# A change to a kernel

A Trainium2 kernel in raw Bass. Each change is traced through the code before it is run; then its result is given, and at the end why.

## The kernel

This version passes the check below. Parts that the changes do not touch are left out, as marked.

~~~python
from contextlib import ExitStack
import numpy as np
import concourse.bass as bass
from concourse import mybir
F32 = mybir.dt.float32
F16 = mybir.dt.float16
I32 = mybir.dt.int32
I8 = mybir.dt.int8
ALU = mybir.AluOpType
ACT = mybir.ActivationFunctionType
AX = mybir.AxisListType
ALL_MAX = bass.bass_isa.ReduceOp.max
P = 128
QUAD = 32
BANK = 512
# ... lines 16 to 52 left out
assert all(hi + lo == step for hi, lo, step in zip(EARLY_HI, EARLY_LO, EARLY_STEPS))
class Count:
    def __init__(self, sem):
        self.sem, self.base, self.off = sem, 0, 0
# ... lines 57 to 63 left out
def layer(nc, x, wq, bq, wk, bk, wv, bv, w1, w2, w3, out):
    TOK, E = x.shape[-2:]
    FF = w1.shape[0]
    HD = QUAD
    HEADS = E // HD
    C = E // P
    T = TOK // P
    SB = TOK // BANK
    ST_BLOCK = BANK // P
    FT = FF // P
    REST = FF - FT * P
    NB = E // BLOCK
    HALVES = E // BANK
    GROUP = 2
# ... lines 78 to 81 left out
    with ExitStack() as whole:
        def sem(name):
            return whole.enter_context(nc.semaphore(name))
        def keep(name, shape, dt=F32):
            return whole.enter_context(nc.sbuf_tensor(name, shape, dt))
        bank = whole.enter_context(nc.psum_tensor("bank", [P, 8, BANK], F32))
# ... lines 88 to 131 left out
def attention(nc, g):
    C, T, E, NB, FT, REST, HEADS, HD, ST_BLOCK = (g[k] for k in "C T E NB FT REST HEADS HD ST_BLOCK".split())
    bank, ident, sem = g["bank"], g["ident"], g["sem"]
# ... lines 135 to 143 left out
    with ExitStack() as mine:
        def sb(name, shape, dt=F32):
            return mine.enter_context(nc.sbuf_tensor(name, shape, dt))
        wT_hi = sb("wT_hi", [P, 3, C, E], F16)
        wT_lo = sb("wT_lo", [P, 3, C, E], F16)
# ... lines 149 to 156 left out
        with nc.sbuf_tensor("w_raw0", [P, C, E], F32) as w_raw0:
# ... lines 158 to 160 left out
        xT_hi = sb("xT_hi", [P, 2, C, P], F16)
        xT_lo = sb("xT_lo", [P, 2, C, P], F16)
# ... lines 163 to 193 left out
        def moments(dve, rows, part, mv, ve, ready):
            for h in range(2):
                last = nc.vector.bn_stats(part[:, h], rows[:, h * BANK:(h + 1) * BANK])
            seq.mark(last)
# ... lines 198 to 212 left out
        def turn(rows, done, to=TURN):
            for h in range(2):
                for c in range(4 * h, 4 * h + 4):
                    last = nc.tensor.transpose(bank[:, to + h, (c % 4) * P:(c % 4 + 1) * P], rows[:, c * P:(c + 1) * P], ident[:])
                last.then_inc(done, 1)
        def split_hi(act, n, hi, turned, hi_done, at=TURN):
            for h in range(2):
                act.wait_ge(turned, 2 * n + h + 1)
                nc.scalar.activation(hi[:, 4 * h:4 * h + 4].rearrange("p c s -> p (c s)"), bank[:, at + h],
                                     ACT.Copy, scale=X_SCALE).then_inc(hi_done, 1)
        def split_lo(dve, n, lo, hi, hi_done, lo_done, at=TURN):
# ... lines 224 to 229 left out
        PAIRS = C // 2
        PART = C // LOADS
# ... lines 232 to 238 left out
        def pair_of(n):
            g, i = divmod(n, PAIRS)
            m, half = divmod(g, 2)
            return g, m, (slice(None), m, slice(2 * i, 2 * i + 2), slice(half * BANK, half * BANK + BANK))
        def pair_banks(n):
            return bank[:, n % SLOTS * 2:n % SLOTS * 2 + 2]
        with (nc.sbuf_tensor("w_raw1", [P, C, E], F32) as w_raw1, nc.sbuf_tensor("w_raw2", [P, C, E], F32) as w_raw2,
# ... lines 246 to 249 left out
            def part_of(g, j):
                return w_raw[g // 2][:, (g % 2 * GROUP_PARTS + j) * PART:(g % 2 * GROUP_PARTS + j + 1) * PART].rearrange("p t d -> p (t d)")
# ... lines 252 to 254 left out
            def _(sp):
                for m in range(3):
                    rows = w_qkv[m].rearrange("(t p) d -> p t d", p=P)
                    for k in range(LOADS):
                        part = slice(k * PART, (k + 1) * PART)
# ... lines 260 to 263 left out
                for m in range(3):
                    sp.dma_start(bias[:, m], b_qkv[m].rearrange("(o n) -> o n", o=1).to_broadcast([P, E])).then_inc(bias_in, 16)
# ... lines 266 to 282 left out
            def _(dve):
                def look(g):
                    for j in BY_VECTOR[g]:
                        wait_part(dve, g, j)
                        nc.vector.tensor_reduce(part_max[:, g, j:j + 1], part_of(g, j), AX.X, ALU.max,
# ... lines 288 to 314 left out
                for n in range(GROUPS * PAIRS):
                    g, m, dst = pair_of(n)
# ... lines 317 to 320 left out
                    nc.vector.scalar_tensor_tensor(wT_lo[dst], pair_banks(n), w_scale[:, g:g + 1], wT_hi[dst],
# ... lines 322 to 338 left out
            def _(act):
                def look(at):
# ... lines 341 to 344 left out
                    nc.scalar.activation(w_abs[:], part_of(g, j), ACT.Abs, accum_out=part_max[:, g, j:j + 1]).then_inc(w_summed, 1)
                looked = 0
                for n in range(GROUPS * PAIRS):
                    g, m, dst = pair_of(n)
# ... lines 349 to 354 left out
                    nc.scalar.activation(wT_hi[dst], pair_banks(n), ACT.Copy, scale=w_scale[:, g:g + 1]).then_inc(w_hi_done, 1)
                split_hi(act, 0, xT_hi[:, 0], x_turned, x_hi_done, X_TURN)
            @block.tensor
            def _(pe):
                def square_lo(n):
                    _, m, (_, _, cs, cols) = pair_of(n)
                    for c in range(cs.start, cs.stop):
                        for at in range(cols.start, cols.stop, P):
                            lo = wT_lo[:, m, c, at:at + P]
                            end = n == GROUPS * PAIRS - 1 and c + 1 == cs.stop and at + P == cols.stop
# ... lines 365 to 375 left out
                for n in range(GROUPS * PAIRS):
# ... lines 377 to 380 left out
                    for c in range(2):
                        for j in range(GROUP_PARTS):
                            if i == 0 and c == 0:
                                wait_part(pe, g, j)
                            last = nc.tensor.transpose(pair_banks(n)[:, c, j * P:(j + 1) * P],
                                                       w_raw[m][:, g % 2 * GROUP_PARTS + j, (2 * i + c) * P:(2 * i + c + 1) * P], ident[:])
                    last.then_inc(w_turned, 1)
# ... lines 388 to 407 left out
        x2_hi = sb("x2_hi", [P, C, P], F16)
        x2_lo = sb("x2_lo", [P, C, P], F16)
# ... lines 410 to 450 left out
        quadrants = [slice(a * QUAD, (a + 1) * QUAD) for a in range(P // QUAD)]
# ... lines 452 to 467 left out
        assert FT == 2 + 3 * LOOP + 1 and REST
        def looks(n, u, it):
# ... lines 470 to 476 left out
            return [(j // 3, j % 3, j, P if j < 3 * FT else REST, (j + 1 - first) % 2, (5, 4)[(j + 1 - first) % 2] * LOOP + 3 + (j - first) // 2 + 1, 1)
                    for j in range(first, first + 6)] if n == T - 2 else []
        def sync(sp, feed):
            def load_ff(tile, m, j, rows, slot, times, behind):
# ... lines 481 to 486 left out
                else:
                    sp.dma_start(ff_raw[:, slot, 0:C * rows].rearrange("p (t h) -> p t h", t=C),
# ... lines 489 to 575 left out
        def vector(dve, feed):
            def evacuate(n, u, it, m, h):
                i = 2 * m + h
                cols = slice(h * BANK, (h + 1) * BANK)
# ... lines 580 to 584 left out
                nc.vector.scalar_tensor_tensor(qkv[:, m % 2, cols], bank[:, (6 * u + i) % PROJ_RING], un_scale[:, i:i + 1],
                                               bias[:, m, cols], ALU.mult, ALU.add).then_inc(evacuated, 1)
            def look_at(tile, m, j, rows, slot, times, behind):
                dve.wait_ge(ff_in[slot], 16 * times)
                if m < 2:
                    part, blocks = slice(0, rows), NB
                else:
                    part, blocks = slice(0, P), C * rows // BLOCK
# ... lines 593 to 598 left out
            def step(n, u, it, project=True, normalize=True, attend=True, end=True, feed=None):
# ... lines 600 to 663 left out
                if it is not None:
                    assert seq.off == MARKS
                    if u == 1:
                        seq.at(before_loop + LOOP * 2 * MARKS)
            def weigh(n):
                dve.wait_ge(context_done, n + 1)
                seq.wait(dve)
                nc.vector.tensor_tensor(probs[:], context, inv_sum[:].unsqueeze(2).to_broadcast([P, QUAD, HD]),
# ... lines 672 to 683 left out
            def center(n):
# ... lines 685 to 687 left out
                nc.vector.tensor_tensor(probs[:], scores, row_max[:].unsqueeze(2).to_broadcast([P, QUAD, HEADS]),
# ... lines 689 to 738 left out
        def scalar(act, feed):
            def place(diag, compact, done):
                for rows in quadrants:
                    last = nc.scalar.activation(diag[rows, :, rows], compact[rows].rearrange("p (t h) -> p t h", h=HEADS), ACT.Copy)
                last.then_inc(done, 1)
# ... lines 744 to 786 left out
        def tensor(pe, feed_program):
            def project_one(n, u, it, m, with_lo, between=None, late=False):
                for h in range(2):
                    i = 2 * m + h
                    to = bank[:, (6 * u + i) % PROJ_RING]
                    cols = slice(h * BANK, (h + 1) * BANK)
# ... lines 793 to 795 left out
                    for c in range(C):
                        passes.append((xT_hi[:, u, c], wT_hi[:, m, c, cols]))
                        if with_lo:
                            passes.append((xT_hi[:, u, c], wT_lo[:, m, c, cols]))
                        passes.append((xT_lo[:, u, c], wT_hi[:, m, c, cols]))
# ... lines 801 to 809 left out
            def step(n, u, it, project=True, normalize=True, attend=True, end=True, feed=None,
                         with_lo=False):
                def score(first, last):
                    score_part(n, end, first, last)
                def mix(first, last):
                    mix_part(n, first, last)
# ... lines 816 to 833 left out
            def score_part(n, end, first, last):
# ... lines 835 to 839 left out
                for t in range(first, last):
                    ins = nc.tensor.matmul(scores[:, t], q_diag[:, t], kT[:, t], start=True, stop=True)
                if last == QUAD:
                    ins.then_inc(scores_done, 1)
            def mix_part(n, first, last):
# ... lines 845 to 847 left out
                for t in range(first, last):
                    ins = nc.tensor.matmul(context[:, t], p_diag[:, t], vT[:, t], start=True, stop=True)
                if last == QUAD:
# ... lines 851 to 854 left out
            def tail(feed):
                def score(first, last):
                    score_part(T, True, first, last)
                def mix(first, last):
                    mix_part(T, first, last)
# ... lines 860 to 886 left out
def feed_forward(nc, g):
    C, T, E, NB, FT, REST, SB, HALVES, GROUP, ST_BLOCK = (g[k] for k in "C T E NB FT REST SB HALVES GROUP ST_BLOCK".split())
    bank, ident, sem = g["bank"], g["ident"], g["sem"]
# ... lines 890 to 898 left out
    ROUNDS = (FT + 1) // GROUP
    UNIT = ((0, 0), (1, 0), (0, 1), (1, 1), (2, 0), (2, 1), (0, 2), (1, 2), (0, 3))
# ... lines 901 to 903 left out
    with ExitStack() as mine:
# ... lines 905 to 907 left out
        w12T_hi = sb("w12T_hi", [P, 2, 2, C, P], F16)
        w12T_lo = sb("w12T_lo", [P, 2, 2, C, P], F16)
        w3T_hi = sb("w3T_hi", [P, 2, E], F16)
        w3T_lo = sb("w3T_lo", [P, 2, E], F16)
        hT_hi = sb("hT_hi", [P, 2, SB * BANK], F16)
        hidden = sb("hidden", [P, 2, BANK])
        hT_lo = sb("hT_lo", [P, 2, SB * BANK], F16)
        signs = sb("signs", [P, SIGN_RING, E], I8)
        w_nat = sb("w_nat", [P, SLOTS, E])
        half = sb("half", [P, 2, E], F16)
        step_part = sb("step_part", [P, E])
        x2T_hi = sb("x2T_hi", [P, T, C, P], F16)
        x2T_lo = sb("x2T_lo", [P, T, C, P], F16)
        acc = sb("acc", [P, T, E])
        EARLY = 2
        ASIDE = 7
        AHEAD_OF_TURN = 2
        early_slots = [part[:].rearrange("p g (k e) -> p (g k) e", e=E)[:, i]
                       for part in (w3T_hi, w3T_lo, hT_hi, hT_lo) for i in range(part.shape[1] * part.shape[2] // E)]
        early_diag = [part[:, 1].rearrange("p m c s -> p (m c) s") for part in (w12T_hi, w12T_lo)]
        assert len(early_slots) == EARLY_SLOTS
        spare = g["ff_raw"][:, 0]
        squares = spare[:, 0:(FT + 1) * 2 * NB].rearrange("p (t m b) -> p t m b", m=2, b=NB)
        norms = spare[:, (FT + 1) * 2 * NB:][:, 0:(FT + 1) * 2].rearrange("p (t m) -> p t m", m=2)
        norm_prod = spare[:, (FT + 1) * 2 * (NB + 1):][:, 0:FT + 1]
        seq = Count(sem("scale_seq"))
        inv_ready = sem("inv_ready")
        ff_max = sem("ff_max")
        ff_max_all = sem("ff_max_all")
        ff_floor = sem("ff_floor")
        ff_root = sem("ff_root")
        scaled = sem("scaled")
        x2_in = [sem(f"x2_in{b}") for b in range(SB)]
        acc_in = [sem(f"acc_in{b}") for b in range(SB)]
        w_in = [sem(f"ffw_in{i}") for i in range(SLOTS)]
        divided = sem("divided")
        held = sem("held3")
        sign_set = sem("sign_set")
        sign_used = sem("sign_used")
        rounded = sem("rounded")
        stepped = sem("stepped")
        diag_made = sem("diag_made")
        early_sign = sem("early_sign")
        early_over = sem("early_over")
        early_used = sem("early_used")
        step_added = sem("step_added")
        half_hi_done = sem("half_hi_done")
        half_lo_done = sem("half_lo_done")
        w_ready = sem("ffw_ready")
        gate_done = sem("gate_done")
        up_done = sem("up_done")
        silu_done = sem("silu_done")
        hidden_done = [sem("hidden_done0"), sem("hidden_done1")]
        h_hi_done = sem("h_hi_done")
        h_lo_done = [sem("h_lo_done0"), sem("h_lo_done1")]
        down_read = [sem("down_read0"), sem("down_read1")]
        down_done = [sem("down_done0"), sem("down_done1")]
        summed = sem("summed")
        stored = sem("stored")
        def down_bank(st, h):
            return bank[:, DOWN_SETS[st % 3][h]]
        def rows_of(m, size):
            return (size, E) if m < 2 else (P, C * size)
        def per_block(table, r, v, size):
            m, ahead = UNIT[v]
            rows, cols = rows_of(m, size)
            if size == P:
                part = table[:].rearrange("p t m b -> p (t m b)")[:, bass.ds((r * 2 + ahead) * (3 * NB) + m * NB, NB)]
            else:
                part = table[0:rows, r * 2 + ahead, m, 0:NB] if m < 2 else table[:, r * 2 + ahead, m, 0::P // size]
            return part.unsqueeze(2).to_broadcast([rows, cols // BLOCK, BLOCK])
        def rounds(eng, body):
            body(0, FULL, opening=True)
            with eng.Fori(1, ROUNDS - 2) as r:
                body(r, FULL)
            body(ROUNDS - 2, (P, P, P, REST))
            body(ROUNDS - 1, (P, REST, 0, 0))
        def size_of(v, sizes):
            return sizes[UNIT[v][1]] if v < len(UNIT) else 0
        def steps_of(w, sizes):
            steps = [divmod(at, STEPS) for at in range(STEP_STARTS[w], STEP_STARTS[w + 1])]
            return [(AHEAD + v, k) for v, k in steps if size_of(AHEAD + v, sizes)]
        FULL = (P, P, P, P)
        first_units = [[(v, k) for k in range(STEPS)] for v in range(AHEAD)]
        def portion(steps, i, n):
            return steps[i * len(steps) // n:(i + 1) * len(steps) // n]
        def ring(v, k):
            return (STEPS * v + k) % SIGN_RING
        def free_slot(eng, v, k):
            at = v * LEVELS + k
            if at >= EARLY_SLOTS:
# ... lines 999 to 1004 stand in the diff
            if m < 2 or size == P:
                return tensor[0:rows, slot]
            return tensor[:, slot].rearrange("p (t h) -> p t h", t=C)[:, :, 0:size]
        def codes_of(v, size):
            m, _ = UNIT[v]
            rows, cols = rows_of(m, size)
            if m < 2 or size == P:
                return w_nat[0:rows, v % SLOTS]
            return w_nat[:, v % SLOTS, 0:cols].rearrange("p (t h) -> p t h", t=C)
        def sync(sp):
            def load(r, v, size):
                m, ahead = UNIT[v]
                rows, cols = rows_of(m, size)
                unit, slot = r * 6 + v, v % SLOTS
                first = (r * 2 + ahead) * P
                if v >= SLOTS:
                    sp.wait_ge(half_lo_done, unit - SLOTS + 1)
                    sp.sem_inc(held, 1)
                if m < 2:
                    sp.dma_start(w_nat[0:rows, slot], (w1, w2)[m][bass.ds(first, rows), :]).then_inc(w_in[slot], 16)
                else:
                    sp.dma_start(w_nat[:, slot, 0:cols].rearrange("p (t h) -> p t h", t=C),
                                 w3.rearrange("(t p) h -> p t h", p=P)[:, :, bass.ds(first, size)]).then_inc(w_in[slot], 16)
            def turn(r, v, size, halves=(0, 1)):
                m, ahead = UNIT[v]
                rows, par, unit = rows_of(m, size)[0], ahead % 2, r * 6 + v
                if m < 2:
                    if v >= AHEAD:
                        sp.wait_ge(hidden_done[1], (r * 2 + ahead - 2) * 2 + 3)
                        sp.sem_inc(held, 1)
                    first = size if m == 1 and size < P else 0
                    to = [w[:, par, 0 if first else m, :, first:first + size] for w in (w12T_hi, w12T_lo)]
                else:
                    for h in range(HALVES):
                        sp.wait_ge(down_read[h], r * T + 3)
                        sp.sem_inc(held, 1)
                    to = [w[:, par].rearrange("p (c s) -> p c s", s=P) for w in (w3T_hi, w3T_lo)]
                for i in halves:
                    sp.wait_ge((half_hi_done, half_lo_done)[i], unit + 1)
                    sp.sem_inc(held, 1)
                    sp.dma_start_transpose(to[i], half[0:rows, i]).then_inc(w_ready, 16)
            def body(r, sizes, opening=False):
                for w in range(WINDOWS):
                    v = AHEAD + 1 + w
                    if opening and w == 0:
                        turn(r, AHEAD - 1, P)
                        load_acc(0, 1)
                        continue
                    if w + 1 < WINDOWS and size_of(v, sizes):
                        load(r, v, size_of(v, sizes))
# ... lines 1055 to 1060 left out
                    if opening and w == 2:
                        load_acc(3, SB)
            def load_acc(first, last):
                sp.wait_ge(g["x1_out"], 16 * T)
                sp.wait_ge(g["x2_out"], 32 * (T + 1))
                for b in range(first, last):
                    tiles = slice(b * ST_BLOCK, (b + 1) * ST_BLOCK)
                    sp.dma_start(acc[:, tiles], x1_dram.rearrange("(t p) e -> p t e", p=P)[:, tiles]).then_inc(acc_in[b], 16)
            def load_tokens(b):
                tiles = slice(b * ST_BLOCK, (b + 1) * ST_BLOCK)
                for part, dram in ((x2T_hi, x2_hi_dram), (x2T_lo, x2_lo_dram)):
                    sp.dma_start(part[:, tiles].rearrange("p t c s -> p t (c s)"),
                                 dram.rearrange("(t p) f -> p t f", p=P)[:, tiles]).then_inc(x2_in[b], 16)
# ... lines 1074 to 1085 left out
            yield
            for b in range(2, SB - 1):
                load_tokens(b)
            yield
            turn(0, 1, P)
            yield
            load(0, 4, P)
            yield
            load_tokens(SB - 1)
            rounds(sp, body)
            for st in range(T):
                sp.wait_ge(down_read[0], (ROUNDS - 1) * T + st + 4)
                sp.wait_ge(summed, (ROUNDS - 1) * T + st + 1 + 2)
                sp.dma_start(out_dram[st * P:(st + 1) * P, :], acc[:, st]).then_inc(stored, 16)
            sp.wait_ge(stored, 16 * T)
        def gpsimd(pool):
            def divide(r, v, size):
                m, _ = UNIT[v]
                rows, cols = rows_of(m, size)
                slot = v % SLOTS
                pool.wait_ge(w_in[slot], (r * (6 // SLOTS) + v // SLOTS + 1) * 16)
                part = w_nat[0:rows, slot, 0:cols].rearrange("p (b e) -> p b e", e=BLOCK)
                nc.gpsimd.tensor_tensor(part, part, per_block(inv_absmax, r, v, size), ALU.mult).then_inc(divided, 1)
            def step_apart(r, v, size):
                rows, cols = rows_of(UNIT[v][0], size)
                unit, slot = r * 6 + v, v % SLOTS
                pool.wait_ge(divided, unit + 1)
                if v > EARLY:
                    pool.wait_ge(rounded, unit + 1)
                else:
                    pool.wait_ge(sign_used, SIGN_RING + unit * STEPS + ASIDE + 1)
                pool.sem_inc(held, 1)
                nc.gpsimd.tensor_scalar(step_part[0:rows, 0:cols], w_nat[0:rows, slot, 0:cols], float(BOUNDS[APART]),
                                        2 * HALF_STEP[APART], ALU.is_gt, ALU.mult).then_inc(stepped, 1)
            def times_absmax(r, v, size):
                rows, cols = rows_of(UNIT[v][0], size)
                unit, slot = r * 6 + v, v % SLOTS
                pool.wait_ge(sign_used, (unit + 1) * STEPS + SIGN_RING)
                pool.wait_ge(stepped, unit + 1)
                nc.gpsimd.tensor_tensor(w_nat[0:rows, slot, 0:cols], w_nat[0:rows, slot, 0:cols], step_part[0:rows, 0:cols],
                                        ALU.add).then_inc(step_added, 1)
                pool.wait_ge(step_added, unit + 1)
                part = w_nat[0:rows, v % SLOTS, 0:cols].rearrange("p (b e) -> p b e", e=BLOCK)
                nc.gpsimd.tensor_tensor(part, part, per_block(absmax, r, v, size), ALU.mult).then_inc(rounded, 1)
            def low_half(r, v, size):
                pool.wait_ge(half_hi_done, r * 6 + v + 1)
                nc.gpsimd.tensor_tensor(part_of(half, v, size, 1), codes_of(v, size), part_of(half, v, size, 0),
                                        ALU.subtract).then_inc(half_lo_done, 1)
            def hidden_lo(r, p, sb_, rows):
# ... lines 1135 to 1141 stand in the diff
                pool.wait_ge(down_read[1], r * T + st + 4)
                nc.gpsimd.tensor_tensor(acc[:, st, BANK:], acc[:, st, BANK:], hidden[:, st % 2], ALU.add).then_inc(summed, 1)
            def body(r, sizes, opening=False):
                for w in range(WINDOWS):
                    v = AHEAD + w
                    if w < 4 and size_of(v + 1, sizes):
                        divide(r, v + 1, size_of(v + 1, sizes))
                    if w < 4 and size_of(v - 1, sizes):
                        low_half(r, v - 1, size_of(v - 1, sizes))
                    if w < 4:
                        hidden_lo(r, w // 2, w % 2 * 2, sizes[w // 2])
                        if size_of(v, sizes):
                            times_absmax(r, v, size_of(v, sizes))
                        if size_of(v + 1, sizes):
                            step_apart(r, v + 1, size_of(v + 1, sizes))
                        hidden_lo(r, w // 2, w % 2 * 2 + 1, sizes[w // 2])
                    else:
                        for i in range(T // 2):
                            add_down(r, (w - 4) * (T // 2) + i)
                            if w == 4 and i == 1 and size_of(v + 1, sizes):
                                divide(r, v + 1, size_of(v + 1, sizes))
                            if w == 5 and i == 1 and size_of(v, sizes):
                                step_apart(r, v, size_of(v, sizes))
                            if i == T // 4 - 1 and size_of(v - 1, sizes):
                                low_half(r, v - 1, size_of(v - 1, sizes))
                            if w == 5 and i == T // 4 and sizes[3]:
                                divide(r + 1, AHEAD, sizes[3])
                        if size_of(v, sizes):
                            times_absmax(r, v, size_of(v, sizes))
                        if w == 5 and sizes[3]:
                            step_apart(r + 1, AHEAD, sizes[3])
            pool.sem_inc(summed, 2)
            pool.sem_inc(rounded, 1)
            pool.sem_inc(stepped, EARLY)
            pool.sem_inc(step_added, EARLY)
            pool.wait_ge(ff_max, 1)
            nc.gpsimd.partition_all_reduce(top_all[:], top[:], P, ALL_MAX).then_inc(ff_max_all, 1)
            pool.wait_ge(inv_ready, 1)
            divide(0, 0, P)
            pool.wait_ge(ff_floor, 1)
            nc.gpsimd.tensor_tensor(top_all[:, 3:4], pow2[:, 3:4], power[:, 1:2], ALU.pow).then_inc(ff_root, 1)
            divide(0, 1, P)
            pool.wait_ge(early_set, 2 * LEVELS)
            for i in range(2):
                if i == 1:
                    divide(0, 2, P)
                pool.wait_ge(projected, 6 * (T - 1) + 2 + 2 * i)
                nc.gpsimd.tensor_tensor(early_diag[i][:, 0:LEVELS], early_steps[:, i].unsqueeze(2).to_broadcast([P, LEVELS, P]),
                                        ident[:].unsqueeze(1).to_broadcast([P, LEVELS, P]), ALU.mult).then_inc(diag_made, 1)
            yield
            yield
            low_half(0, 0, P)
            step_apart(0, 2, P)
            divide(0, 3, P)
            yield
            low_half(0, 1, P)
            yield
            times_absmax(0, 2, P)
            step_apart(0, 3, P)
            pool.wait_ge(inv_ready, 3)
            rounds(pool, body)
        def scalar(act):
            def compare(r, steps, sizes):
                for v, k in steps:
                    size = size_of(v, sizes)
                    rows, cols = rows_of(UNIT[v][0], size)
                    unit = r * 6 + v
                    if k == 0:
                        act.wait_ge(divided, unit + 1)
                    act.wait_ge(sign_used, unit * STEPS + k + 1)
                    nc.scalar.activation(signs[0:rows, ring(v, k), 0:cols], w_nat[0:rows, v % SLOTS, 0:cols], ACT.Sign,
                                         scale=COMPARE[SUMMED[k]][0], bias=compare_bias[0:rows, SUMMED[k]:SUMMED[k] + 1]).then_inc(sign_set, 1)
            def early_signs(v, first, last):
                for k in range(first, last):
                    if k in EARLY_VECTOR:
                        continue
                    if k == 0:
                        act.wait_ge(divided, v + 1)
                    free_slot(act, v, k)
                    nc.scalar.activation(early_slots[(v * LEVELS + k) % EARLY_SLOTS], w_nat[:, v], ACT.Sign, scale=COMPARE[k][0],
                                         bias=compare_bias[:, k:k + 1]).then_inc(early_sign, 1)
            def high_half(r, v, size):
                unit = r * 6 + v
# ... lines 1225 to 1231 stand in the diff
                act.wait_ge(h_lo_done[par], tile * 2 + sb_ // 2 + 1)
                if p == 0 and sb_ < 2:
                    act.wait_ge(summed, r * T + sb_ + 1)
                nc.scalar.activation(hidden[0:rows, par], bank[0:rows, GATE + par], ACT.Silu,
                                     scale=un_scale[0:rows, 0:1]).then_inc(silu_done, 1)
            def hidden_hi(r, p, sb_, rows):
                tile, par = r * 2 + p, sb_ % 2
                act.wait_ge(hidden_done[par], tile * 2 + sb_ // 2 + 2)
                nc.scalar.activation(hT_hi[0:rows, p, sb_ * BANK:(sb_ + 1) * BANK], hidden[0:rows, par], ACT.Copy).then_inc(h_hi_done, 1)
            def drain(r, st):
                act.wait_ge(down_done[1], r * T + st + 1)
                if st < 2:
                    act.wait_ge(h_lo_done[st], (r * 2 + 1) * 2 + 3)
                act.wait_ge(summed, r * T + st + 1)
                nc.scalar.activation(hidden[:, st % 2], down_bank(st, 1), ACT.Copy,
                                     scale=un_scale[:, 2:3]).then_inc(down_read[1], 1)
            def body(r, sizes, opening=False):
                for w in range(WINDOWS):
                    v = AHEAD + w
                    steps, turn = steps_of(w, sizes), size_of(v - 1, sizes)
                    if opening and w < 4:
                        if w == 0:
                            steps = steps[AHEAD_OF_TURN:]
                        silu(r, w // 2, w % 2 * 2, P)
                        if w > 0:
                            hidden_hi(r, (w - 1) // 2, (w - 1) % 2 * 2 + 1, P)
                        compare(r, portion(steps, 0, 4), sizes)
                        high_half(r, v - 1, P)
                        compare(r, portion(steps, 1, 4), sizes)
                        hidden_hi(r, w // 2, w % 2 * 2, P)
                        compare(r, portion(steps, 2, 4), sizes)
                        silu(r, w // 2, w % 2 * 2 + 1, P)
                        compare(r, portion(steps, 3, 4), sizes)
                        continue
                    if w < 4:
                        compare(r, portion(steps, 0, 4), sizes)
                        if w > 0:
                            hidden_hi(r, (w - 1) // 2, (w - 1) % 2 * 2 + 1, sizes[(w - 1) // 2])
                        compare(r, portion(steps, 1, 4), sizes)
                        silu(r, w // 2, w % 2 * 2, sizes[w // 2])
                        if turn:
                            high_half(r, v - 1, turn)
                        compare(r, portion(steps, 2, 4), sizes)
                        hidden_hi(r, w // 2, w % 2 * 2, sizes[w // 2])
                        compare(r, portion(steps, 3, 4), sizes)
                        silu(r, w // 2, w % 2 * 2 + 1, sizes[w // 2])
                        continue
                    tiles = T // 2
                    for i in range(tiles):
                        compare(r, portion(steps, i, tiles), sizes)
                        if w == 4 and i == 1:
                            hidden_hi(r, 1, SB - 1, sizes[1])
                        drain(r, (w - 4) * tiles + i)
                        if i == tiles // 2 - 1 and turn:
                            high_half(r, v - 1, turn)
            early_signs(0, 0, 2)
            yield
            early_signs(0, 2, 5)
            compare(0, first_units[2][:6], FULL)
            yield
            early_signs(0, 5, LEVELS)
            early_signs(1, 0, 2)
            compare(0, first_units[2][6:9], FULL)
            yield
            early_signs(1, 2, 5)
            yield
            high_half(0, 0, P)
            early_signs(1, 5, 10)
            yield
            early_signs(1, 10, LEVELS)
            compare(0, first_units[2][9:], FULL)
            high_half(0, 1, P)
            compare(0, steps_of(0, FULL)[:AHEAD_OF_TURN], FULL)
            yield
            rounds(act, body)
        def vector(dve):
            V = nc.vector
            def sum_steps(r, steps, sizes):
                for v, k in steps:
                    rows, cols = rows_of(UNIT[v][0], size_of(v, sizes))
                    unit = r * 6 + v
                    total = bank[0:rows, SUM:SUM + 2].rearrange("p b n -> p (b n)")[:, 0:cols]
                    dve.wait_ge(sign_set, unit * STEPS + k + 1)
                    part = signs[0:rows, ring(v, k), 0:cols]
                    dve.wait_ge(sign_used, unit * STEPS + SIGN_RING + k)
                    before, to = total, total
                    if v == EARLY and k <= ASIDE:
                        before = step_part[:]
                    if v == EARLY and k < ASIDE:
                        to = step_part[:]
                    if k == STEPS - 1:
                        to = w_nat[0:rows, v % SLOTS, 0:cols]
                        dve.wait_ge(stepped, unit + 1)
                    if k == 0:
                        V.tensor_scalar(to, part, HALF_STEP[SUMMED[0]], -HALF_STEP[APART], ALU.mult, ALU.add).then_inc(sign_used, 1)
                    else:
                        V.scalar_tensor_tensor(to, part, HALF_STEP[SUMMED[k]], before, ALU.mult, ALU.add).then_inc(sign_used, 1)
            def early_compares(v, first, last):
                for k in range(first, last):
                    if k not in EARLY_VECTOR:
                        continue
                    if k == EARLY_VECTOR[0]:
                        dve.wait_ge(divided, v + 1)
                    free_slot(dve, v, k)
                    V.tensor_scalar(early_slots[(v * LEVELS + k) % EARLY_SLOTS], w_nat[:, v], float(BOUNDS[k]), -0.5,
                                    ALU.is_gt, ALU.add).then_inc(early_over, 1)
# ... lines 1338 to 1342 left out
            def hidden_value(r, p, sb_, rows):
                tile, par = r * 2 + p, sb_ % 2
                dve.wait_ge(silu_done, tile * SB + sb_ + 1)
                if rows == P:
                    dve.wait_ge(up_done, tile * SB + sb_ + 1)
                up = bank[0:rows, UP + par] if rows == P else bank[rows:2 * rows, GATE + par]
                V.scalar_tensor_tensor(hidden[0:rows, par], up, un_scale[0:rows, 1:2], hidden[0:rows, par],
                                       ALU.mult, ALU.mult).then_inc(hidden_done[par], 1)
# ... lines 1351 to 1360 left out
            def invert(first, last):
                tiles = slice(first, last)
                V.reciprocal(inv_absmax[:, tiles], inv_absmax[:, tiles]).then_inc(inv_ready, 1)
# ... lines 1364 to 1369 left out
            def set_scales():
# ... lines 1371 to 1375 left out
                for m in range(3):
                    last = V.tensor_scalar(absmax[:, :, m], absmax[:, :, m], w_scale[:, m:m + 1], None, ALU.mult)
                last.then_inc(scaled, 1)
# ... lines 1379 to 1382 left out
            def add_down(r, st):
                dve.wait_ge(acc_in[st // ST_BLOCK], 16)
                dve.wait_ge(down_done[0], r * T + st + 1)
                V.scalar_tensor_tensor(acc[:, st, 0:BANK], down_bank(st, 0), un_scale[:, 2:3], acc[:, st, 0:BANK],
                                       ALU.mult, ALU.add).then_inc(down_read[0], 1)
            def body(r, sizes, opening=False):
                for w in range(WINDOWS):
                    steps = steps_of(w, sizes)
                    if opening and w == 0:
# ... lines 1392 to 1396 left out
                        continue
                    if opening and w < 4:
# ... lines 1399 to 1402 left out
                        continue
                    if w < 4:
# ... lines 1405 to 1408 left out
                        continue
                    tiles = T // 2
                    for i in range(tiles):
                        add_down(r, (w - 4) * tiles + i)
                        sum_steps(r, portion(steps, i, tiles), sizes)
# ... lines 1414 to 1431 left out
            yield
            early_compares(0, 9, LEVELS)
            yield
            sum_steps(0, first_units[2][4:ASIDE], FULL)
            yield
            early_compares(1, 0, 6)
            yield
            early_codes(0)
            yield
            early_compares(1, 6, LEVELS)
            sum_steps(0, first_units[2][ASIDE:ASIDE + 1], FULL)
            set_un_scales()
            invert(FT // 2, FT + 1)
            yield
            sum_steps(0, first_units[2][ASIDE + 1:ASIDE + 3], FULL)
            yield
            early_codes(1)
            yield
            sum_steps(0, first_units[2][ASIDE + 3:ASIDE + 4], FULL)
            yield
            sum_steps(0, first_units[2][ASIDE + 4:], FULL)
            yield
            rounds(dve, body)
        def tensor(pe):
            hooks = []
            def gate_up(r, p, sb_, rows, part=(0, 1)):
                tile, par = r * 2 + p, sb_ % 2
                toks = slice(sb_ * ST_BLOCK, (sb_ + 1) * ST_BLOCK)
                pe.wait_ge(x2_in[sb_], 32)
                pe.wait_ge(hidden_done[par], tile * 2 + sb_ // 2 + 1)
                if p == 0 and sb_ < 2:
                    for h in range(HALVES):
                        pe.wait_ge(down_read[h], r * T + 1 + sb_)
                if rows < P:
                    products = ((0, GATE, gate_done, 2 * rows),)
                else:
                    products = tuple(((0, GATE, gate_done, P), (1, UP, up_done, P))[m] for m in part)
                for m, to, done, outs in products:
                    if sb_ == 0:
                        units = 2 * p + m + 1 if rows == P else 2 * p + 2
                        pe.wait_ge(w_ready, (r * 6 + units) * 32)
                    dst = bank[0:outs, to + par]
                    for c in range(C):
                        hi, lo = w12T_hi[:, p, m, c, 0:outs], w12T_lo[:, p, m, c, 0:outs]
                        nc.tensor.matmul(dst, hi, x2T_hi[:, toks, c], start=c == 0, stop=False)
                        nc.tensor.matmul(dst, hi, x2T_lo[:, toks, c], start=False, stop=False)
                        last = nc.tensor.matmul(dst, lo, x2T_hi[:, toks, c], start=False, stop=c == C - 1)
                    last.then_inc(done, 1)
            def down(r, st, rows):
                toks = slice(st * P, (st + 1) * P)
                if st % ST_BLOCK == 0:
                    sb_ = st // ST_BLOCK
                    pe.wait_ge(h_lo_done[sb_ % 2], (r * 2 + 1) * 2 + sb_ // 2 + 2)
                if st in (1, 2):
                    pe.wait_ge(hidden_done[st - 1], (r * 2 + 1) * 2 + 3)
                for h in range(HALVES):
                    cols = slice(h * BANK, (h + 1) * BANK)
                    if st >= 3:
                        pe.wait_ge(down_read[h], r * T + st + 1)
                    elif st == 0:
                        pe.wait_ge(down_read[h], r * T + 3)
# ... lines 1493 to 1498 stand in the diff
                    last.then_inc(down_done[h], 1)
            def body(r, sizes, opening=False):
                for w in range(4):
                    if opening and w == 0:
                        gate_up(r, 0, 0, P, (0,))
                        hooks[0]()
                        gate_up(r, 0, 1, P, (0,))
                        gate_up(r, 0, 0, P, (1,))
                        gate_up(r, 0, 1, P, (1,))
                        continue
                    gate_up(r, w // 2, w % 2 * 2, sizes[w // 2])
                    gate_up(r, w // 2, w % 2 * 2 + 1, sizes[w // 2])
                pe.wait_ge(w_ready, (r * 6 + 6) * 32)
                for st in range(T):
                    down(r, st, sizes[0:GROUP])
            def early_sums(v, first, last, between=None):
                signs_before = [sum(i not in EARLY_VECTOR for i in range(k + 1)) for k in range(LEVELS)]
                pe.wait_ge(diag_made, 2)
                for k in range(first, last):
                    signs_here = v * (LEVELS - len(EARLY_VECTOR)) + signs_before[k]
                    if k in EARLY_VECTOR:
                        pe.wait_ge(early_over, v * LEVELS + k + 1 - signs_here)
                    else:
                        pe.wait_ge(early_sign, signs_here)
                    for i in range(2):
                        for h in range(HALVES):
                            done = nc.tensor.matmul(bank[:, SUM + 2 * v + h], early_diag[i][:, k],
                                                        early_slots[(v * LEVELS + k) % EARLY_SLOTS][:, h * BANK:(h + 1) * BANK],
                                                        start=k == 0 and i == 0, stop=k == LEVELS - 1 and i == 1)
                            at, slots = (k - first) * 4 + i * 2 + h, (last - first) * 4
                            if between:
                                between(at * QUAD // slots, (at + 1) * QUAD // slots)
                    done.then_inc(early_used, 1)
            early_sums(0, 0, 2)
            score = yield
            early_sums(0, 2, 7, score)
            early_sums(0, 7, LEVELS)
            early_sums(1, 0, 5)
            mix = yield
            early_sums(1, 5, 10, mix)
            early_sums(1, 10, LEVELS)
            last_turn = yield
            yield
            pe.wait_ge(rounded, EARLY + 1)
            hooks.append(last_turn)
            rounds(pe, body)
        return sync, gpsimd, vector, scalar, tensor
_INS = ["L0_attn_hidden_states", "L0_attn_wq", "L0_attn_bq", "L0_attn_wk", "L0_attn_bk", "L0_attn_wv", "L0_attn_bv",
        "L0_ffn_w1", "L0_ffn_w2", "L0_ffn_w3"]
def kernel(**inputs):
# ... lines 1549 to 1561 left out
~~~

## The check

Each version is built for the chip and then run in the instruction-level simulator with its race detector on. The run must end, and the outputs must be finite and agree with the reference within bounds. A version can fail by a data race, a semaphore race, a deadlock, NaN or inf, wrong values, a read of memory that it has not written, or a refusal by the build. The simulator fills memory that was never written with NaN and refuses most reads of bytes that still belong to an earlier tile.

## Change 1, to the kernel above

~~~diff
--- before.py
+++ after.py
@@ -999,6 +999,7 @@
                 eng.wait_ge(early_used, at - EARLY_SLOTS + 1)
             else:
                 eng.wait_ge(projected, 6 * (T - 1) + (4 if at < 5 else 6))
+        assert 2 * REST == P
         def part_of(tensor, v, size, slot):
             m, _ = UNIT[v]
             rows, cols = rows_of(m, size)
@@ -1135,7 +1136,8 @@
                 tile, par = r * 2 + p, sb_ % 2
                 cols = slice(sb_ * BANK, (sb_ + 1) * BANK)
                 pool.wait_ge(h_hi_done, tile * SB + sb_ + 1)
-                nc.gpsimd.tensor_tensor(hT_lo[0:rows, p, cols], hidden[0:rows, par], hT_hi[0:rows, p, cols],
+                low = hT_hi[REST:2 * REST, p, cols] if rows == REST else hT_lo[0:rows, p, cols]
+                nc.gpsimd.tensor_tensor(low, hidden[0:rows, par], hT_hi[0:rows, p, cols],
                                         ALU.subtract).then_inc(h_lo_done[par], 1)
             def add_down(r, st):
                 pool.wait_ge(acc_in[st // ST_BLOCK], 16)
@@ -1225,7 +1227,11 @@
                 act.wait_ge(rounded, unit + 2)
                 if v > 0:
                     act.wait_ge(w_ready, unit * 32)
-                nc.scalar.activation(part_of(half, v, size, 0), codes_of(v, size), ACT.Copy).then_inc(half_hi_done, 1)
+                if UNIT[v][0] == 2 and size == REST:
+                    codes = codes_of(v, size).unsqueeze(2).to_broadcast([P, C, 2, REST])
+                    nc.scalar.activation(half[:, 0].rearrange("p (t i h) -> p t i h", t=C, i=2), codes, ACT.Copy).then_inc(half_hi_done, 1)
+                else:
+                    nc.scalar.activation(part_of(half, v, size, 0), codes_of(v, size), ACT.Copy).then_inc(half_hi_done, 1)
             def silu(r, p, sb_, rows):
                 tile, par = r * 2 + p, sb_ % 2
                 act.wait_ge(gate_done, tile * SB + sb_ + 1)
@@ -1493,6 +1499,10 @@
                     for p in range(GROUP):
                         k = slice(0, rows[p])
                         dst = down_bank(st, h)
+                        if rows[p] == REST:
+                            nc.tensor.matmul(dst, hT_hi[:, p, toks], w3T_hi[:, p, cols], start=p == 0, stop=False)
+                            last = nc.tensor.matmul(dst, hT_hi[k, p, toks], w3T_lo[k, p, cols], start=False, stop=p == GROUP - 1)
+                            continue
                         nc.tensor.matmul(dst, hT_hi[k, p, toks], w3T_hi[k, p, cols], start=p == 0, stop=False)
                         nc.tensor.matmul(dst, hT_hi[k, p, toks], w3T_lo[k, p, cols], start=False, stop=False)
                         last = nc.tensor.matmul(dst, hT_lo[k, p, toks], w3T_hi[k, p, cols], start=False, stop=p == GROUP - 1)
~~~

### Trace

1. The hunks.
- Hunk 1: adds `assert 2 * REST == P`; touches `REST`, `P`.
- Hunk 2: `hidden_lo` on GpSimd; when `rows == REST` the output moves from `hT_lo[0:rows, p, cols]` to `hT_hi[REST:2 * REST, p, cols]`; semaphores `h_hi_done`, `h_lo_done[par]` unchanged.
- Hunk 3: `high_half` on ScalarE; for a w3 unit of size `REST`, writes all of `half[:, 0]` as [P, C, 2, REST] from a broadcast of `codes_of(v, size)`; `half_hi_done`.
- Hunk 4: `down` on TensorE; for `rows[p] == REST`, two matmuls replace three, the first reading `hT_hi[:, p, toks]` and `w3T_hi[:, p, cols]` over 128 partitions; `down_done[h]`.

2. The assert. The values of E and FF come from `x.shape` and `w1.shape`. The passing code reads `bank[rows:2 * rows, GATE + par]` and writes `w12T[..., first:first + size]` with `first = size`, so 2·REST ≤ 128. `moments` and `turn` use two banks of 512 and eight chunks, so E = 1024, C = 8. With `FT == 2 + 3 * LOOP + 1` and an odd FT, FF = 2752 gives FT = 21, REST = 64, ROUNDS = 11. The printed lines are consistent with REST = 64; the trace uses that.

3. When the new branches run. `body(ROUNDS - 2, (P, P, P, REST))` and `body(ROUNDS - 1, (P, REST, 0, 0))`. `UNIT[5] = (2, 1)` is the w3 unit with ahead 1; `UNIT[4] = (2, 0)`. In rounds 0 to ROUNDS−2, `size_of(5)` is `sizes[1] = P` and `down` gets `sizes[0:2] = (P, P)`: old path throughout. The REST at `sizes[3]` of round ROUNDS−2 belongs to `UNIT[8] = (0, 3)` and the `divide(r + 1, AHEAD, ...)` call, not to an m == 2 `high_half`. Only in the last round: `hidden_lo(r, 1, sb_, REST)`, `high_half(r, 5, REST)`, `down` with `rows = (P, REST)`, p = 1. All are outside `Fori`.

4. Hunk 3, shapes. For m == 2, `rows_of` gives (P, C·size) = (128, 512); `codes_of` returns `w_nat[:, slot, 0:512]` as [128, 8, 64]. `unsqueeze(2)` and the broadcast give [128, 8, 2, 64] with step 0 on the new dim, on the input only. The output `half[:, 0]` is 1024 elements split t = 8, i = 2, h = 64: equal shape, three free dims, every element written once. Before, `part_of` wrote columns t·128 + 0..63; now columns t·128 + 64..127 carry the same codes as well.

5. Does the wider write race with a reader of `half[:, 0]`? The readers are the previous unit's `dma_start_transpose(to[0], half[0:rows, 0])` and `low_half`. `act.wait_ge(w_ready, unit * 32)` stays in front: 32 per unit, both transposes of every earlier unit complete, and the second of those waited on `half_lo_done`, so the earlier `low_half` is finished too. The same unit's `low_half` waits `half_hi_done ≥ r * 6 + v + 1` and reads `part_of(half, v, size, 0)`, columns 0..63 of each chunk, whose values are the same as before. One increment per call on either branch, so the counts hold.

6. What lands in `w3T_hi`. `turn` for m == 2 has `rows = P` and `to = w[:, par]` as [p, c, s = 128], source `half[0:128, i]` whole, in both versions. The transpose puts column c·128 + j of `half` on partition j, chunk c. So `w3T_hi[0:64, 1]` holds the hi codes for hidden units 0..63 and `w3T_hi[64:128, 1]` a copy of them. All 128 partitions are written by that DMA. `w3T_lo[64:128, 1]` holds stale values from an earlier unit, and the new code reads only `w3T_lo[k]` with k = 0:64. TensorE waits `w_ready ≥ (r * 6 + 6) * 32` before any `down`, which includes unit 5.

7. Hunk 4, arithmetic. A matmul computes `lhsT.T @ rhs` over partitions. First: sum over 0..63 of h_hi·w_hi plus sum over 64..127 of h_lo·w_hi (copy), given hunk 2. Second: h_hi·w_lo over 0..63. These are the three old products. Flags: p = 0 opens with `start=True`; p = 1 has `start=False` twice and `stop=True` on `last`, which carries `down_done[h]` after the loop. Both operands start at partition 0; dtype F16 as before; `dst` is one bank.

8. Hunk 2, ordering of the new write `hT_hi[64:128, 1, cols]`.
- Earlier writer: ScalarE `hidden_hi` of round ROUNDS−2 (128 rows). In the last round `hidden_hi` for p = 1 writes only `hT_hi[0:64]`, disjoint partitions, and GpSimd waits `h_hi_done ≥ tile * SB + sb_ + 1`, which counts the earlier round's writes too.
- Earlier reader: `down` of round ROUNDS−2 reading `hT_hi[0:128, 1, toks]`. Chain: `h_hi_done` ← `hidden_hi` waits `hidden_done[par]` ← `hidden_value` waits `silu_done` ← `silu` waits `gate_done` ← the last matmul of `gate_up` in this round. The Trainium skill, page "PSUM — Partial Sum Buffer", states that matmuls start and complete in program order, so the previous round's `down` matmuls are complete. Is this the same chain that already guards ScalarE's overwrite of `hT_hi[0:rows]`? It is, one link longer.
- Later reader: `down` waits `h_lo_done[sb_ % 2] ≥ (r * 2 + 1) * 2 + sb_ // 2 + 2`. Per parity each tile adds 2 increments; `silu` waiting `tile * 2 + sb_ // 2 + 1` before the first trip implies a preset of 1 (in lines left out). For tile 2r + 1, sb_ = 0: 1 + 2(2r + 1) + 1 = (2r + 1)·2 + 2, the waited value; sb_ = 3 gives (2r + 1)·2 + 3 on parity 1, also equal. The wait names exactly the instruction that now writes partitions 64..127.

9. Hunk 2, operand legality. Inputs `hidden[0:64]` and `hT_hi[0:64]` start at partition 0; the output starts at partition 64, all in SBUF. The compiler check quoted in the Trainium skill, page "VectorE: DVE Perf Modes", compares the start partitions of the SBUF inputs, and these agree. The page "GPSIMD Engine Reference" gives each core its own 16 partitions for ordinary elementwise work; whether an output may start on another quadrant than the inputs, the Trainium skill does not say. The start is quadrant-aligned and 64 partitions long. Input and output share the tensor `hT_hi` but no byte. This question stays open: nothing printed shows a refusal, and nothing printed excludes one.

10. Remaining places. `hT_lo[:, 1]` is neither written nor read in the last round. `early_slots` alias `hT_hi` only before the rounds begin. No buffer, bank or semaphore is added, and no wait is removed.

11. Weighing. No fault is established. Data flow, counts and arithmetic close in steps 5 to 8. The riskiest new access is GpSimd's write to `hT_hi[64:128, 1, cols]`; its ordering is closed by `pool.wait_ge(h_hi_done, tile * SB + sb_ + 1)` before it and TensorE's `h_lo_done` wait after it. The possible failures are a build refusal of the partition-shifted GpSimd output, or the assert. The forecast is a pass, with refusal as the second outcome.

Verdict before the run: it passes the check (chance of passing: 77 in 100).

### Result

The version failed with a data race.

~~~text
RaceCondition: Serialization hazard (Pool instruction with Q7 core 4 writing SBUF partitions 64-79 then Pool instruction with Q7 core 0 writing SBUF partitions 64-79): the earlier instruction is Pool instruction #677 and engine Pool is only synchronized with Pool instructions through #674 when the current instruction issues; two Q7 cores both reading, or both writing, the same 16 SBUF partitions at the same time can corrupt data and hang the Pool engine (seen on trn2 hardware). Make the Pool engine wait for the earlier instruction's completion before it issues the current one.
Earlier instruction:
I-2314 :  PL TensorTensor wait:S[half_hi_done]>=65 out=[dt.float16@half_set+1024:[[2048, 128], [1, 1024]]] in=[dt.float32@w_nat_set+1024:[[3072, 128], [1, 1024]], dt.float16@half_set:[[2048, 128], [1, 1024]]] op=AluOpType.subtract  update:S[half_lo_done]++1
Current instruction:
I-2316 :  PL TensorTensor wait:S[h_hi_done]>=85 out=[dt.float16@hT_hi_set+264192:[[4096, 64], [1, 512]]] in=[dt.float32@hidden_set:[[1024, 64], [1, 512]], dt.float16@hT_hi_set+2048:[[4096, 64], [1, 512]]] op=AluOpType.subtract  update:S[h_lo_done0]++1
~~~

## Trying a fix

I-2314 is `low_half(10, 4, P)`: 10·6+4+1 = 65, writing 128 partitions of `half`, core 4 on 64-79. I-2316 is `hidden_lo(10, 1, 0, REST)`: 21·4+0+1 = 85. Change 1's `low = hT_hi[REST:2 * REST, p, cols]` starts its output at partition 64, so core 0 writes 64-79. Its one wait, `h_hi_done`, does not cover `low_half`. Pool order holds no core back. The slip recurs at each switch between shifted and ordinary writes: before `sb_` 1 `times_absmax(10, 5, REST)`, before `sb_` 2 `low_half(10, 5, REST)`, and after shifted writes `times_absmax`, `low_half` and `add_down`. A repair that keeps this shifted GpSimd output must order both sides. `hidden_lo` is the one place common to all: wait for the preceding ordinary instruction, then for the shifted write's own `h_lo_done`.

~~~diff
--- before.py
+++ after.py
@@ -1136,8 +1136,13 @@
                 tile, par = r * 2 + p, sb_ % 2
                 cols = slice(sb_ * BANK, (sb_ + 1) * BANK)
+                if rows == REST:
+                    pool.wait_ge(half_lo_done, r * 6 + 5 + sb_ // 2)
+                    pool.wait_ge(rounded, r * 6 + 6 + (1 if sb_ > 0 else 0))
                 pool.wait_ge(h_hi_done, tile * SB + sb_ + 1)
                 low = hT_hi[REST:2 * REST, p, cols] if rows == REST else hT_lo[0:rows, p, cols]
                 nc.gpsimd.tensor_tensor(low, hidden[0:rows, par], hT_hi[0:rows, p, cols],
                                         ALU.subtract).then_inc(h_lo_done[par], 1)
+                if rows == REST:
+                    pool.wait_ge(h_lo_done[par], tile * 2 + sb_ // 2 + 2)
             def add_down(r, st):
                 pool.wait_ge(acc_in[st // ST_BLOCK], 16)
~~~

Before each shifted write `half_lo_done` reaches 65 or 66 and `rounded` 66 or 67, covering the ordinary Pool writes ahead of it. Afterwards `h_lo_done[par]` reaches 44 or 45, the counts `down` also uses. All these increments come from instructions already issued, so no cycle of waits arises, and later Pool increments follow the waits. The preset of one in `h_lo_done` is likely but rests on left-out lines. A second fault in the doubled w3 rows remains possible, though less likely than a pass. Chance of passing: 86 in 100.

The patched version passed the check.

The run confirms that the added waits close the reported race and that `hT_hi[REST:2 * REST]` stays as the output; the patched version was not run on a chip. No run tested the waits one by one. Of the twelve waits issued, at least six are surplus: `rounded` 66 at `sb_` 0, which `step_apart(10, 5, REST)` already awaited; `half_lo_done` at `sb_` 1 and `rounded` at `sb_` 2, which repeat counts already awaited; and the three between the shifted writes of `sb_` 2 and 3, which follow each other and use the same cores. Given up is Pool overlap around those writes. The preset rested on left-out lines.

## Why change 1 failed

The deciding rule comes from the message: two Q7 cores must not both read, or both write, the same 16 partitions at the same time; here even the tensors differ. The Trainium skill, "GPSIMD Engine Reference", says consecutive Pool instructions are no barrier between cores. Before the change, these calls' operands all started at partition 0, so each core kept its partitions. The message reports corruption and hangs on trn2; chip not run.

The trace in hindsight. Step 9 noted that the GpSimd page "gives each core its own 16 partitions", saw the shifted output, and asked only about a build refusal. It did not ask which core writes partitions 64..127, and it skipped that page's warning that cores run ahead into the next instruction.

Step 8 checked only accesses to `hT_hi`, as if only shared bytes could conflict. Step 5 met `low_half` only as a reader of `half[:, 0]`; no step listed the Pool neighbours of `hidden_lo`, before or after it.

Step 11's "its ordering is closed by `pool.wait_ge(h_hi_done, tile * SB + sb_ + 1)`" is false: that wait does not order the Pool instructions around it. Its list of possible failures, "a build refusal of the partition-shifted GpSimd output, or the assert", left out the race that occurred.

The message confirms REST = 64 and last round r = 10. Neither the assert nor the build refused the kernel, and the patched version passed with the shifted output, so the data flow, counts and arithmetic of steps 5 to 7 were not the fault.

To carry over. When a change makes any operand of a GpSimd compute instruction, read or written, start on another partition, count the cores from that start and list the Pool instructions issued before and after it. Check that a wait, direct or through other engines, or an explicit drain orders the two instructions wherever different cores both read, or both write, the same 16 partitions, even in different tensors.
